# A change to a kernel

A Trainium2 kernel in Tile for eight cores. Each change is traced through the code before it is run; then its result is given, and at the end why.

## The inputs

From the reference program:

~~~python
kernel_name = 'mk_adaln_d1_jaxref_r4_faec64'
~~~

The reference program's inputs, by name, type and shape, before any split over the cores:

~~~text
L0_attn_x: bfloat16 [4, 1024, 1024]
L0_attn_wq_w: bfloat16 [1024, 1024]
L0_attn_wq_b: bfloat16 [1024]
L0_attn_wk_w: bfloat16 [1024, 256]
L0_attn_wk_b: bfloat16 [256]
L0_attn_wv_w: bfloat16 [1024, 256]
L0_attn_wv_b: bfloat16 [256]
L0_attn_wo_w: bfloat16 [1024, 1024]
L0_attn_wo_b: bfloat16 [1024]
L0_ffn_router_w: bfloat16 [4, 1024]
L0_ffn_A: bfloat16 [4, 16, 1024]
L0_ffn_B: bfloat16 [4, 1024, 16]
L0_c: bfloat16 [4, 1024]
L0_wmod: bfloat16 [1024, 6144]
~~~

## The kernel

This version passes the check below. Lines that stand in the diff are not repeated here, as marked.

~~~python
import contextlib
import math
import numpy as np
# ... lines 4 to 9 stand in the diff
ALU = mybir.AluOpType
AF = mybir.ActivationFunctionType
# ... lines 12 to 23 stand in the diff
    wq, wk, wv, wo = (ins["L0_attn_w%s_w" % k] for k in "qkvo")
    bq, bk, bv, bo = (ins["L0_attn_w%s_b" % k] for k in "qkvo")
# ... lines 26 to 45 stand in the diff
        ident = cst.tile([128, 128], F16, name="ident")
# ... lines 47 to 91 stand in the diff
        nc.vector.tensor_scalar_add(sil[:], sil[:], 1.0)
        nc.vector.reciprocal(sil[:], sil[:])
        silh = cst.tile([32, 128], F16, name="silh")
        nc.vector.tensor_mul(silh[:], sil[:], csb[:])
        tp = psM.tile([128, 32], F16, tag="m", name="tp")
        nc.tensor.transpose(tp[:], silh[:], ident[0:32, 0:32])
# ... lines 98 to 116 stand in the diff
        )
# ... lines 118 to 129 stand in the diff
            nc.vector.bn_stats(st[:, 1], src[:, 512:1024])
            mv = wrk.tile([128, 2], F32, name="mv", tag="mv")
            nc.vector.bn_aggr(mv[:], st[:].rearrange("p a b -> p (a b)"))
            lnv = wrk.tile([128, 1], F32, name="lnv", tag="lnv")
            nc.scalar.activation(lnv[:], mv[:, 1:2], AF.Ln, bias=epsv[:])
# ... lines 135 to 303 stand in the diff
            s = {}
            def o_transpose():
                ps = psM.tile([128, 8, 128], F16, tag="m", name="otp")
                for c in range(8):
                    nc.tensor.transpose(ps[:, c], osb[:, t, c * 128 : (c + 1) * 128], ident[:])
                s["oT"] = wrk.tile([128, 8, 128], F16, name="oT", tag="oT")
                nc.vector.tensor_copy(s["oT"][:], ps[:])
                s["x1"] = wrk.tile([128, 1024], F32, name="x1", tag="x1")
            def proj(nh):
                ps = psM.tile([128, 512], F32, tag="m", name="wops")
                for c in range(8):
                    nc.tensor.matmul(ps[:], s["oT"][:, c], wog[:, c, nh * 512 : (nh + 1) * 512], start=(c == 0), stop=(c == 7))
                nc.vector.tensor_add(s["x1"][:, nh * 512 : (nh + 1) * 512], ps[:], xb[:, t, nh * 512 : (nh + 1) * 512])
            def ln2():
                s["xh"] = wrk.tile([128, 1024], F16, name="xh2", tag="xh2")
                layernorm(s["x1"][:], s["xh"][:])
            def h_transpose():
                ps = psM.tile([128, 8, 128], F16, tag="m", name="htp")
                for c in range(8):
                    nc.tensor.transpose(ps[:, c], s["xh"][:, c * 128 : (c + 1) * 128], ident[:])
                s["hT"] = wrk.tile([128, 8, 128], F16, name="hT2", tag="hT2")
                nc.vector.tensor_copy(s["hT"][:], ps[:])
            def mid():
                ps = psM.tile([128, 68], F32, tag="m", name="mips")
                for c in range(8):
                    nc.tensor.matmul(ps[:], s["hT"][:, c], ARM[:, c], start=(c == 0), stop=(c == 7))
                ml = wrk.tile([128, 72], F32, name="ml", tag="ml")
                nc.vector.memset(ml[:, 68:72], -3.0e38)
                nc.vector.tensor_add(ml[:, 0:68], ps[:], abias[:])
                top = wrk.tile([128, 8], F32, name="top", tag="top")
                nc.vector.max(top[:], ml[:, 64:72])
                nm = wrk.tile([128, 1], F32, name="nm", tag="nm")
                nc.vector.tensor_scalar_mul(nm[:], top[:, 0:1], -1.0)
                ex = wrk.tile([128, 4], F32, name="ex", tag="ex")
                nc.scalar.activation(ex[:], ml[:, 64:68], AF.Exp, bias=nm[:])
                gt = wrk.tile([128, 4, 1], F32, name="gt", tag="gt")
                gs = wrk.tile([128, 1], F32, name="gs", tag="gs")
                nc.vector.scalar_tensor_tensor(
                    gt[:].rearrange("p e o -> p (e o)"), ml[:, 64:68], top[:, 1:2], ex[:], ALU.is_ge, ALU.mult, accum_out=gs[:]
                )
                nc.vector.reciprocal(gs[:], gs[:])
                mg = wrk.tile([128, 4, 16], F16, name="mg", tag="mg")
                nc.vector.scalar_tensor_tensor(
                    mg[:], ml[:, 0:64].rearrange("p (e r) -> p e r", r=16), gs[:], gt[:].to_broadcast([128, 4, 16]), ALU.mult, ALU.mult
                )
                ps2 = psM.tile([64, 128], F16, tag="m", name="mgps")
                nc.tensor.transpose(ps2[:], mg[:].rearrange("p e r -> p (e r)"), ident[:])
                s["mg"] = wrk.tile([64, 128], F16, name="mgT", tag="mgT")
                nc.vector.tensor_copy(s["mg"][:], ps2[:])
            def delta(nh):
                ps = psM.tile([128, 512], F32, tag="m", name="dps")
# ... lines 355 to 380 stand in the diff
~~~

## The check

Each version is built for the chip and then run in the instruction-level simulator with its race detector on. The run must end, and the outputs must be finite and agree with the reference within bounds. A version can fail by a data race, a semaphore race, a deadlock, NaN or inf, wrong values, a read of memory that it has not written, or a refusal by the build. The simulator fills memory that was never written with NaN and refuses most reads of bytes that still belong to an earlier tile. Tile gives a tile its slot at its first write; tiles of one tag take their slots in the order in which the code first writes them, while other ready work may be reordered; a deadlock over slots is found when the kernel is built.

## Change 1, to the kernel above

~~~diff
--- before.py
+++ after.py
@@ -4,6 +4,7 @@
 import concourse.bass as bass
 import concourse.tile as tile
 from concourse import mybir
+from concourse.libnrt import PhysicalAddress, get_dma_mask_from_physical, logical_to_physical_core_id
 F32 = mybir.dt.float32
 F16 = mybir.dt.float16
 BF16 = mybir.dt.bfloat16
@@ -12,12 +13,19 @@
 AX = mybir.AxisListType
 PSUM = bass.MemoryType.PSUM
 EXP_SHIFT = -72.0
-CHUNKS = [(0, 256), (256, 256)]
+CHUNKS = [(0, 256), (256, 128), (384, 128)]
+ENGINES_SAME, ENGINES_CROSS = 16, 8
 def input_shard_spec():
     return {
-        "L0_attn_x": (("core_a", "core_b"), None, None),
+        "L0_attn_x": (("core_a", "core_b"), "hbm", None),
         "L0_wmod": (None, ("core_a", "core_b", "hbm")),
     }
+def _peer(arm, rank):
+    phys = logical_to_physical_core_id(arm.logical - arm.logical % 8 + rank, arm.node_id_4)
+    me = int(arm) % 128
+    pa = PhysicalAddress.from_phys(phys, node_id=arm.node_id_4)
+    mask = get_dma_mask_from_physical(me, phys)
+    return {"pid": pa.pnc, "routing_id": pa.rid, "dma_engine_mask": mask}, bin(mask).count("1")
 def kernel(tc, ins, outs):
     nc = tc.nc
     x, wmod, cin = ins["L0_attn_x"], ins["L0_wmod"], ins["L0_c"]
@@ -26,20 +34,50 @@
     router, A, B = ins["L0_ffn_router_w"], ins["L0_ffn_A"], ins["L0_ffn_B"]
     out = outs[0][:, :, :].rearrange("b s d -> (b s) d")
     groups = [list(range(8))]
+    pool_only = [mybir.EngineType.Pool]
     pid = nc.partition_id()
-    half = pid % 2
     batch = pid // 2
     with (
         tc.sbuf_pool(name="cst", bufs=1) as cst,
         tc.sbuf_pool(name="wrk", bufs=2) as wrk,
-        tc.sbuf_pool(name="ppool", bufs=6) as ppool,
+        tc.sbuf_pool(name="ppool", bufs=10) as ppool,
         tc.tile_pool(name="psS", bufs=3, space=PSUM) as psS,
         tc.tile_pool(name="psO", bufs=1, space=PSUM) as psO,
         tc.tile_pool(name="psM", bufs=1, space=PSUM) as psM,
+        tc.tile_pool(name="dram", bufs=1, space=bass.MemoryType.DRAM) as dram,
         contextlib.ExitStack() as stack,
     ):
         early_cm = tc.sbuf_pool(name="early", bufs=1)
         early = early_cm.__enter__()
+        csb = cst.tile([32, 128], BF16, name="csb")
+        nc.sync.dma_start(csb[:], cin[:, :].rearrange("b (c p) -> (b c) p", p=128))
+        wm = early.tile([128, 8, 768], BF16, name="wm")
+        wmv = wmod[:, :].rearrange("(c p) n -> p c n", p=128)
+        for k in range(4):
+            nc.sync.dma_start(wm[:, 2 * k : 2 * k + 2], wmv[:, 2 * k : 2 * k + 2])
+        xs = cst.tile([128, 4, 1024], BF16, name="xs")
+        xrows = x[0].rearrange("(t p) d -> p t d", p=128)
+        for t in range(4):
+            nc.sync.dma_start(xs[:, t], xrows[:, t])
+        wks = cst.tile([128, 8, 256], BF16, name="wks")
+        nc.sync.dma_start(wks[:], wk[:, :].rearrange("(c p) n -> p c n", p=128))
+        wqs = cst.tile([128, 8, 1024], BF16, name="wqs")
+        wqv = wq[:, :].rearrange("(c p) n -> p c n", p=128)
+        nc.sync.dma_start(wqs[:, :, 0:512], wqv[:, :, 0:512])
+        wvs = cst.tile([128, 8, 256], BF16, name="wvs")
+        nc.sync.dma_start(wvs[:], wv[:, :].rearrange("(c p) n -> p c n", p=128))
+        nc.sync.dma_start(wqs[:, :, 512:1024], wqv[:, :, 512:1024])
+        wos = cst.tile([128, 8, 1024], BF16, name="wos")
+        wov = wo[:, :].rearrange("(cc j f d) n -> j d cc f n", cc=2, j=4, f=4)
+        for j in range(4):
+            for i in range(2):
+                nc.sync.dma_start(wos[32 * j : 32 * j + 32, 4 * i : 4 * i + 4], wov[j, :, i])
+        arows = cst.tile([68, 1024], BF16, name="arows")
+        nc.sync.dma_start(arows[0:64, :], A[:, :, :].rearrange("e r d -> (e r) d"))
+        nc.sync.dma_start(arows[64:68, :], router[:, :])
+        bsb = cst.tile([128, 8, 4, 16], BF16, name="bsb")
+        for e in range(4):
+            nc.sync.dma_start(bsb[:, :, e], B[e].rearrange("(c p) r -> p c r", p=128))
         ident_d = nc.inline_tensor(np.eye(128, dtype=np.float32))
         identf = cst.tile([128, 128], F32, name="identf")
         nc.gpsimd.dma_start(identf[:], ident_d[:])
@@ -47,45 +85,27 @@
         nc.vector.tensor_copy(ident[:], identf[:])
         identb = cst.tile([128, 128], BF16, name="identb")
         nc.vector.tensor_copy(identb[:], identf[:])
+        brow = cst.tile([10, 128], BF16, name="brow")
+        nc.gpsimd.dma_start(
+            brow[0:8, :].rearrange("g (j d) -> g j d", j=4)[0:4], bq[0:512].rearrange("(j f d) -> f j d", j=4, f=4)
+        )
+        nc.gpsimd.dma_start(
+            brow[4:8, :].rearrange("g (j d) -> g j d", j=4), bq[512:1024].rearrange("(j f d) -> f j d", j=4, f=4)
+        )
+        nc.gpsimd.dma_start(brow[8:10, :], bk[:].rearrange("(g p) -> g p", p=128))
+        bvb = cst.tile([128, 256], BF16, name="bvb")
+        nc.gpsimd.dma_start(bvb[:], bv[:].unsqueeze(0).to_broadcast([128, 256]))
+        bob = cst.tile([128, 1024], BF16, name="bob")
+        nc.gpsimd.dma_start(bob[:], bo[:].unsqueeze(0).to_broadcast([128, 1024]))
         shift = cst.tile([128, 1], F32, name="shift")
         nc.vector.memset(shift[:], EXP_SHIFT)
         epsv = cst.tile([128, 1], F32, name="epsv")
         nc.vector.memset(epsv[:], 1e-5)
-        csb = cst.tile([32, 128], BF16, name="csb")
-        nc.sync.dma_start(csb[:], cin[:, :].rearrange("b (c p) -> (b c) p", p=128))
-        wm = early.tile([128, 8, 768], BF16, name="wm")
-        wmv = wmod[:, :].rearrange("(c p) n -> p c n", p=128)
-        nc.sync.dma_start(wm[:, 0:4], wmv[:, 0:4])
-        nc.sync.dma_start(wm[:, 4:8], wmv[:, 4:8])
-        xs = cst.tile([128, 8, 1024], BF16, name="xs")
-        xrows = x[0]
-        own = xrows[bass.ds(half * 512, 512), :].rearrange("(t p) d -> p t d", p=128)
-        oth = xrows[bass.ds(512 - half * 512, 512), :].rearrange("(t p) d -> p t d", p=128)
-        for t in range(4):
-            nc.sync.dma_start(xs[:, t], own[:, t])
-        for t in range(4):
-            nc.sync.dma_start(xs[:, 4 + t], oth[:, t])
-        wks = early.tile([128, 8, 256], BF16, name="wks")
-        nc.scalar.dma_start(wks[:], wk[:, :].rearrange("(c p) n -> p c n", p=128))
-        wvs = early.tile([128, 8, 256], BF16, name="wvs")
-        nc.scalar.dma_start(wvs[:], wv[:, :].rearrange("(c p) n -> p c n", p=128))
-        wqs = early.tile([128, 8, 1024], BF16, name="wqs")
-        nc.scalar.dma_start(wqs[:], wq[:, :].rearrange("(c p) n -> p c n", p=128))
-        brow = cst.tile([10, 128], BF16, name="brow")
-        nc.sync.dma_start(brow[0:8, :], bq[:].rearrange("(g p) -> g p", p=128))
-        nc.sync.dma_start(brow[8:10, :], bk[:].rearrange("(g p) -> g p", p=128))
-        bvb = cst.tile([128, 256], BF16, name="bvb")
-        nc.gpsimd.dma_start(bvb[:], bv[:].unsqueeze(0).to_broadcast([128, 256]))
-        bob = early.tile([128, 1024], BF16, name="bob")
-        nc.gpsimd.dma_start(bob[:], bo[:].unsqueeze(0).to_broadcast([128, 1024]))
-        wos = cst.tile([128, 8, 1024], BF16, name="wos")
-        nc.sync.dma_start(wos[:], wo[:, :].rearrange("(c p) n -> p c n", p=128))
-        arows = early.tile([68, 1024], BF16, name="arows")
-        nc.sync.dma_start(arows[0:64, :], A[:, :, :].rearrange("e r d -> (e r) d"))
-        nc.sync.dma_start(arows[64:68, :], router[:, :])
-        bsb = early.tile([128, 8, 4, 16], BF16, name="bsb")
-        for e in range(4):
-            nc.sync.dma_start(bsb[:, :, e], B[e].rearrange("(c p) r -> p c r", p=128))
+        mall = cst.tile([128, 8, 24], F32, name="mall")
+        KT = [cst.tile([128, 2, 512], F16, name="KT%d" % k) for k in range(2)]
+        V = [[cst.tile([128, 4, 4, 33], F16, name="V%d%d" % (k, i)) for i in range(2)] for k in range(2)]
+        land = dram.tile([3, 8, 128, 1024], BF16, name="land")
+        last = cst.tile([128, 8, 1024], BF16, name="last")
         sil = cst.tile([32, 128], F32, name="sil")
         nc.vector.tensor_scalar(sil[:], csb[:], -80.0, -1.0, ALU.max, ALU.mult)
         nc.scalar.activation(sil[:], sil[:], AF.Exp)
@@ -98,19 +118,21 @@
         silT = cst.tile([128, 4, 8], F16, name="silT")
         nc.vector.tensor_copy(silT[:].rearrange("p b c -> p (b c)"), tp[:])
         mps = psM.tile([128, 6, 4], F32, tag="m", name="mps")
-        for j in range(6):
-            for c in range(8):
+        for c in range(8):
+            for j in range(6):
                 nc.tensor.matmul(
                     mps[:, j, :], wm[:, c, j * 128 : (j + 1) * 128], silT[:, :, c],
-                    start=(c == 0), stop=(c == 7),
+                    start=(c == 0 and j == 0), stop=(c == 7 and j == 5),
                 )
         mloc = cst.tile([128, 24], F32, name="mloc")
         nc.vector.tensor_copy(mloc[:], mps[:].rearrange("p j b -> p (j b)"))
-        mall = cst.tile([128, 8, 24], F32, name="mall")
-        with tc.collective(replica_groups=groups, shared_outs=[mall[:]], sems=1) as cc:
-            (recv,) = cc.sems
-            inc = cc.remote_dma_broadcast_einops(mall[:], mloc[:], remote_sem=recv, repeat="R p f -> S p R f")
-            cc.wait_inc(recv, inc, acquire=[mall[:]])
+        cc = stack.enter_context(tc.collective(
+            replica_groups=groups, sems=9,
+            shared_outs=[mall[:], KT[1][:], V[1][0][:], V[1][1][:], land[:], last[:]],
+        ))
+        s_mod, s_k, s_v, s_y = cc.sems[0], cc.sems[1:3], cc.sems[3:5], cc.sems[5:9]
+        inc = cc.remote_dma_broadcast_einops(mall[:], mloc[:], remote_sem=s_mod, repeat="R p f -> S p R f")
+        cc.wait_inc(s_mod, inc, acquire=[mall[:]])
         mod = cst.tile([128, 48], F32, name="mod")
         nc.vector.tensor_copy(
             mod[:], mall[:].rearrange("p r (j b) -> p (r j) b", b=4)[:, :, bass.ds(batch, 1)].rearrange("p n b -> p (n b)")
@@ -118,12 +140,6 @@
         sa, ca, ga, sb, cb, gb = (mod[:, 8 * v : 8 * v + 8] for v in range(6))
         nc.vector.tensor_scalar_add(ca, ca, 1.0)
         nc.vector.tensor_scalar_add(cb, cb, 1.0)
-        sgn = cst.tile([128, 8], F32, name="sgn")
-        for g_ in (ga, gb):
-            nc.vector.tensor_scalar(sgn[:], g_, 0.0, 2.0, ALU.is_ge, ALU.mult)
-            nc.vector.tensor_scalar_add(sgn[:], sgn[:], -1.0)
-            nc.vector.tensor_mul(g_, g_, sgn[:])
-            nc.vector.scalar_tensor_tensor(g_, g_, 0.25, sgn[:], ALU.max, ALU.mult)
         def layernorm(src, dst):
             st = wrk.tile([128, 2, 6], F32, name="st", tag="st")
             nc.vector.bn_stats(st[:, 0], src[:, 0:512])
@@ -135,169 +151,207 @@
             rstd = wrk.tile([128, 1], F32, name="rstd", tag="rstd")
             nc.scalar.activation(rstd[:], lnv[:], AF.Exp, scale=-0.5)
             nc.vector.tensor_scalar(dst, src, mv[:, 0:1], rstd[:], ALU.subtract, ALU.mult)
-        hT = early.tile([128, 8, 1024], F16, name="hT")
-        for hf in range(2):
-            xh = wrk.tile([128, 4, 1024], F16, name="xh", tag="xh")
-            for t in range(4):
-                layernorm(xs[:, hf * 4 + t], xh[:, t])
-            for cp in range(4):
-                tps = psS.tile([128, 2, 512], F16, tag="s", name="tps")
-                for c2 in range(2):
-                    c = cp * 2 + c2
-                    for t in range(4):
-                        nc.tensor.transpose(tps[:, c2, t * 128 : (t + 1) * 128], xh[:, t, c * 128 : (c + 1) * 128], ident[:])
-                for c2 in range(2):
-                    c = cp * 2 + c2
-                    dst = hT[:, c, hf * 512 : (hf + 1) * 512]
-                    if c2 == 0:
-                        nc.vector.tensor_scalar(dst, tps[:, c2], ca[:, c : c + 1], sa[:, c : c + 1], ALU.mult, ALU.add)
-                    else:
-                        nc.scalar.activation(dst, tps[:, c2], AF.Identity, bias=sa[:, c : c + 1], scale=ca[:, c : c + 1])
+        hT = cst.tile([128, 8, 512], F16, name="hT")
+        xh = early.tile([128, 4, 1024], F16, name="xh")
+        for t in range(4):
+            layernorm(xs[:, t], xh[:, t])
+        for cp in range(4):
+            tps = psS.tile([128, 2, 512], F16, tag="s", name="tps")
+            for c2 in range(2):
+                c = cp * 2 + c2
+                for t in range(4):
+                    nc.tensor.transpose(tps[:, c2, t * 128 : (t + 1) * 128], xh[:, t, c * 128 : (c + 1) * 128], ident[:])
+            for c2 in range(2):
+                c = cp * 2 + c2
+                if c2 == 0:
+                    nc.vector.tensor_scalar(hT[:, c], tps[:, c2], ca[:, c : c + 1], sa[:, c : c + 1], ALU.mult, ALU.add)
+                else:
+                    nc.scalar.activation(hT[:, c], tps[:, c2], AF.Identity, bias=sa[:, c : c + 1], scale=ca[:, c : c + 1])
         bps = psM.tile([128, 10], BF16, tag="m", name="bps")
         nc.tensor.transpose(bps[:], brow[:], identb[0:10, 0:10])
         bcol = cst.tile([128, 10], F32, name="bcol")
         nc.vector.tensor_copy(bcol[:], bps[:])
-        KT = early.tile([128, 2, 1024], F16, name="KT")
-        KR = cst.tile([128, 8, 1024], F16, name="KR")
-        for cc_ in range(2):
-            for hf in range(2):
-                ps = psS.tile([128, 512], F32, tag="s", name="kps")
-                for c in range(8):
-                    nc.tensor.matmul(
-                        ps[:], wks[:, c, cc_ * 128 : (cc_ + 1) * 128], hT[:, c, hf * 512 : (hf + 1) * 512],
-                        start=(c == 0), stop=(c == 7),
-                    )
-                nc.vector.tensor_scalar_add(KT[:, cc_, hf * 512 : (hf + 1) * 512], ps[:], bcol[:, 8 + cc_ : 9 + cc_])
-            for j in range(4):
-                for f in range(4):
-                    nc.sync.dma_start(KR[32 * f : 32 * f + 32, cc_ * 4 + j, :], KT[32 * j : 32 * j + 32, cc_, :])
-        V = cst.tile([128, 8, 8, 33], F16, name="V")
-        nc.gpsimd.memset(V[:, :, :, 32:33], 1.0)
-        for rt in range(8):
-            ps = psS.tile([128, 8, 32], F32, tag="s", name="vps")
-            for c in range(8):
-                nc.tensor.matmul(
-                    ps[:].rearrange("p g d -> p (g d)"), hT[:, c, rt * 128 : (rt + 1) * 128], wvs[:, c, :],
-                    start=(c == 0), stop=(c == 7),
-                )
-            nc.vector.tensor_add(V[:, rt, :, 0:32], ps[:], bvb[:].rearrange("p (g d) -> p g d", d=32))
+        for i in range(2):
+            nc.gpsimd.memset(V[0][i][:, :, :, 32:33], 1.0)
         QT = cst.tile([128, 8, 512], F16, name="QT")
-        for g in range(8):
-            ps = psS.tile([128, 512], F32, tag="s", name="qps")
-            for c in range(8):
-                nc.tensor.matmul(
-                    ps[:], wqs[:, c, g * 128 : (g + 1) * 128], hT[:, c, 0:512],
-                    start=(c == 0), stop=(c == 7),
-                )
-            nc.vector.tensor_scalar_add(QT[:, g, :], ps[:], bcol[:, g : g + 1])
+        wqg = wqs[:].rearrange("p c (i j f d) -> p c i f j d", i=2, j=4, f=4)
+        wqp = cst.tile([128, 8, 8, 128], BF16, name="wqp")
+        def k_proj(i, pool, tag):
+            st = {}
+            def part(a):
+                if a == 0:
+                    st["ps"] = pool.tile([128, 512], F32, tag=tag, name="kps")
+                for c in range(4 * a, 4 * a + 4):
+                    nc.tensor.matmul(st["ps"][:], wks[:, c, i * 128 : (i + 1) * 128], hT[:, c], start=(c == 0), stop=(c == 7))
+                if a == 1:
+                    nc.vector.tensor_scalar_add(KT[0][:, i], st["ps"][:], bcol[:, 8 + i : 9 + i])
+            return [lambda: part(0), lambda: part(1), lambda: send_pair(KT[1][:, i], KT[0][:, i], s_k[i])]
+        def q_proj(g, pool, tag):
+            st = {}
+            def part(a):
+                if a == 0:
+                    nc.vector.tensor_copy(wqp[:, g].rearrange("p c (j d) -> p c j d", d=32), wqg[:, :, g // 4, g % 4])
+                    st["ps"] = pool.tile([128, 512], F32, tag=tag, name="qps")
+                for c in range(4 * a, 4 * a + 4):
+                    nc.tensor.matmul(st["ps"][:], wqp[:, g, c], hT[:, c], start=(c == 0), stop=(c == 7))
+                if a == 1:
+                    nc.vector.tensor_scalar_add(QT[:, g], st["ps"][:], bcol[:, g : g + 1])
+            return [lambda: part(0), lambda: part(1)]
+        def v_proj(i, pool, tag):
+            st = {}
+            def part(a):
+                if a == 0:
+                    st["ps"] = pool.tile([128, 4, 4, 32], F32, tag=tag, name="vps")
+                for t in range(2 * a, 2 * a + 2):
+                    for c in range(8):
+                        nc.tensor.matmul(
+                            st["ps"][:, t].rearrange("p j d -> p (j d)"), hT[:, c, t * 128 : (t + 1) * 128], wvs[:, c, i * 128 : (i + 1) * 128],
+                            start=(c == 0), stop=(c == 7),
+                        )
+                if a == 1:
+                    for t in range(4):
+                        nc.vector.tensor_add(
+                            V[0][i][:, t, :, 0:32], st["ps"][:, t], bvb[:, i * 128 : (i + 1) * 128].rearrange("p (j d) -> p j d", d=32)
+                        )
+            return [lambda: part(0), lambda: part(1), lambda: send_pair(V[1][i][:], V[0][i][:], s_v[i])]
+        def send_pair(dst, src, sem):
+            for arm in tc.SwitchCoreId(pool_only):
+                to, n = _peer(arm, (arm.logical % 8) ^ 1)
+                assert n == ENGINES_SAME
+                cc.remote_dma(dst, src, remote_sem=sem, **to)
+            cc.wait_inc(sem, ENGINES_SAME, acquire=[dst])
+        for step in k_proj(0, psS, "s") + q_proj(0, psS, "s") + v_proj(0, psS, "s"):
+            step()
+        wog = wos[:].bitcast(F16)
+        gabc = cst.tile([128, 1024], F32, name="gabc")
+        gw = cst.tile([128, 1024], F32, name="gw")
+        xb = cst.tile([128, 4, 1024], F32, name="xb")
+        ART = cst.tile([128, 8, 68], F16, name="ART")
+        ARM = cst.tile([128, 8, 68], F16, name="ARM")
+        abias = cst.tile([128, 68], F32, name="abias")
+        bg = cst.tile([128, 8, 64], F16, name="bg")
+        BG = cst.tile([64, 1024], F16, name="BG")
         gah = cst.tile([128, 8], F16, name="gah")
-        nc.vector.tensor_copy(gah[:], ga)
         sbh = cst.tile([128, 8], F16, name="sbh")
-        nc.vector.tensor_copy(sbh[:], sb)
-        gabc = cst.tile([128, 1024], F32, name="gabc")
-        for hf in range(2):
+        def gates():
+            sgn = cst.tile([128, 8], F32, name="sgn")
+            for g_ in (ga, gb):
+                nc.vector.tensor_scalar(sgn[:], g_, 0.0, 2.0, ALU.is_ge, ALU.mult)
+                nc.vector.tensor_scalar_add(sgn[:], sgn[:], -1.0)
+                nc.vector.tensor_mul(g_, g_, sgn[:])
+                nc.vector.scalar_tensor_tensor(g_, g_, 0.25, sgn[:], ALU.max, ALU.mult)
+            nc.vector.tensor_copy(gah[:], ga)
+            nc.vector.tensor_copy(sbh[:], sb)
+        def gate_rows(hf):
             ps = psM.tile([128, 512], F32, tag="m", name="gps")
             for k in range(4):
                 c = hf * 4 + k
                 nc.tensor.matmul(ps[:, k * 128 : (k + 1) * 128], gah[:, c : c + 1].to_broadcast([128, 128]), ident[:], start=True, stop=True)
             nc.vector.tensor_copy(gabc[:, hf * 512 : (hf + 1) * 512], ps[:])
-        wog = wos[:].bitcast(F16)
-        for c in range(8):
+        def gate_wo(c):
             nc.gpsimd.tensor_mul(wog[:, c], wos[:, c], gabc[:])
-        gw = cst.tile([128, 1024], F32, name="gw")
-        nc.gpsimd.tensor_mul(gw[:], bob[:], gabc[:])
-        ART = cst.tile([128, 8, 68], F16, name="ART")
-        ARM = cst.tile([128, 8, 68], F16, name="ARM")
-        for hf in range(2):
+        def a_rows(hf):
             ps = psM.tile([128, 4, 68], BF16, tag="m", name="aps")
             for k in range(4):
                 c = hf * 4 + k
                 nc.tensor.transpose(ps[:, k], arows[:, c * 128 : (c + 1) * 128], identb[0:68, 0:68])
             nc.vector.tensor_copy(ART[:, hf * 4 : hf * 4 + 4], ps[:])
-        for c in range(8):
-            nc.vector.tensor_scalar_mul(ARM[:, c], ART[:, c], cb[:, c : c + 1])
-        ps = psM.tile([128, 68], F32, tag="m", name="abps")
-        for c in range(8):
-            nc.tensor.matmul(ps[:], sbh[:, c : c + 1].to_broadcast([128, 128]), ART[:, c], start=(c == 0), stop=(c == 7))
-        abias = cst.tile([128, 68], F32, name="abias")
-        nc.vector.tensor_copy(abias[:], ps[:])
-        bg = early.tile([128, 8, 64], F16, name="bg")
-        for c in range(8):
-            nc.vector.tensor_scalar(bg[:, c], bsb[:, c].rearrange("p e r -> p (e r)"), gb[:, c : c + 1], 4.0, ALU.mult, ALU.mult)
-        ps = psM.tile([64, 8, 128], F16, tag="m", name="bgps")
-        for c in range(8):
-            nc.tensor.transpose(ps[:, c], bg[:, c], ident[:])
-        BG = cst.tile([64, 1024], F16, name="BG")
-        nc.vector.tensor_copy(BG[:], ps[:].rearrange("p c q -> p (c q)"))
+            for k in range(4):
+                c = hf * 4 + k
+                nc.vector.tensor_scalar_mul(ARM[:, c], ART[:, c], cb[:, c : c + 1])
+        def a_bias():
+            ps = psM.tile([128, 68], F32, tag="m", name="abps")
+            for c in range(8):
+                nc.tensor.matmul(ps[:], sbh[:, c : c + 1].to_broadcast([128, 128]), ART[:, c], start=(c == 0), stop=(c == 7))
+            nc.vector.tensor_copy(abias[:], ps[:])
+        def b_gate():
+            for c in range(8):
+                nc.vector.tensor_scalar(bg[:, c], bsb[:, c].rearrange("p e r -> p (e r)"), gb[:, c : c + 1], 4.0, ALU.mult, ALU.mult)
+        def b_rows():
+            ps = psM.tile([64, 8, 128], F16, tag="m", name="bgps")
+            for c in range(8):
+                nc.tensor.transpose(ps[:, c], bg[:, c], ident[:])
+            nc.vector.tensor_copy(BG[:], ps[:].rearrange("p c q -> p (c q)"))
+        def x_bias(t):
+            if t == 0:
+                nc.gpsimd.tensor_mul(gw[:], bob[:], gabc[:])
+            nc.gpsimd.tensor_add(xb[:, t], xs[:, t], gw[:])
         early_cm.__exit__(None, None, None)
         late = stack.enter_context(tc.sbuf_pool(name="late", bufs=1, reuse_waits="tile"))
         scale = 1.0 / math.sqrt(32.0)
         osb = late.tile([128, 4, 1024], F16, name="osb")
         ysb = late.tile([128, 4, 1024], BF16, name="ysb")
-        xb = late.tile([128, 4, 1024], F32, name="xb")
-        for t in range(4):
-            nc.gpsimd.tensor_add(xb[:, t], xs[:, t], gw[:])
-        def attention(q0, nq, steps):
+        def attention(q0, nq, steps, own_first):
             nqt, kpu = nq // 128, 512 // nq
-            units = [(g, kg, hp) for g in range(8) for kg in range(8 // kpu) for hp in range(2)]
+            per_g = 8 // kpu
+            pairs = [(g, kg) for g in range(8) for kg in range(per_g)]
+            if own_first:
+                h = per_g // 2
+                own = [(g, kg) for g in range(2) for kg in range(h)]
+                peer = [(g, kg) for g in range(2) for kg in range(h, per_g)]
+                score_order = own + peer + pairs[2 * per_g :]
+            else:
+                score_order = list(pairs)
+            pv_order = list(pairs)
             ptiles = {}
             otile = {}
-            def scores(u):
-                g, kg, hp = units[u]
+            done = set()
+            def scores(pr, hp):
+                g, kg = pr
                 sp = psS.tile([128, 2, kpu, nq], F32, tag="s", name="sp")
                 for kk in range(kpu):
-                    for f2 in range(2):
-                        f = hp * 2 + f2
+                    for j2 in range(2):
+                        j = hp * 2 + j2
                         kt = kg * kpu + kk
                         nc.tensor.matmul(
-                            sp[:, f2, kk, :],
-                            KR[32 * f : 32 * f + 32, g, kt * 128 : (kt + 1) * 128],
-                            QT[32 * f : 32 * f + 32, g, q0 : q0 + nq],
+                            sp[:, j2, kk, :],
+                            KT[kt // 4][32 * j : 32 * j + 32, g // 4, kt % 4 * 128 : (kt % 4 + 1) * 128],
+                            QT[32 * j : 32 * j + 32, g, q0 : q0 + nq],
                             start=True, stop=True,
                         )
-                return sp
-            def softexp(u, sp):
                 pt = ppool.tile([128, 2, kpu, nq], BF16, tag="p", name="pt")
                 nc.scalar.activation(pt[:], sp[:], AF.Exp, bias=shift[:], scale=scale)
-                ptiles[u] = pt
-            def pv(u):
-                g, kg, hp = units[u]
-                pt = ptiles.pop(u)
-                first = kg == 0 and hp == 0
-                last = kg == 8 // kpu - 1 and hp == 1
-                if first:
+                ptiles[pr, hp] = pt
+            def pv(pr):
+                g, kg = pr
+                if kg == 0:
                     otile[g] = psO.tile([128, nqt, 4, 33], F32, tag="o", name="ot")
                 ot = otile[g]
-                for kk in range(kpu):
-                    kt = kg * kpu + kk
-                    for f2 in range(2):
-                        f = hp * 2 + f2
-                        for t in range(nqt):
-                            nc.tensor.matmul(
-                                ot[:, t, f, :], pt[:, f2, kk, t * 128 : (t + 1) * 128], V[:, kt, g, :],
-                                start=(first and kk == 0 and f2 == 0 and t == 0),
-                                stop=(last and kk == kpu - 1 and f2 == 1 and t == nqt - 1),
-                            )
-                if last:
+                for hp in range(2):
+                    pt = ptiles.pop((pr, hp))
+                    for kk in range(kpu):
+                        kt = kg * kpu + kk
+                        for j2 in range(2):
+                            j = hp * 2 + j2
+                            for t in range(nqt):
+                                nc.tensor.matmul(
+                                    ot[:, t, j, :], pt[:, j2, kk, t * 128 : (t + 1) * 128], V[kt // 4][g // 4][:, kt % 4, j, :],
+                                    start=(kg == 0 and hp == 0 and kk == 0 and j2 == 0 and t == 0),
+                                    stop=(kg == per_g - 1 and hp == 1 and kk == kpu - 1 and j2 == 1 and t == nqt - 1),
+                                )
+                if kg == per_g - 1:
                     rl = wrk.tile([128, nqt, 4, 1], F32, name="rl", tag="rl")
                     nc.vector.reciprocal(rl[:], ot[:, :, :, 32:33])
                     t0 = q0 // 128
-                    for t in range(nqt):
-                        nc.vector.tensor_mul(
-                            osb[:, t0 + t, g * 128 : (g + 1) * 128].rearrange("p (f d) -> p f d", d=32),
-                            ot[:, t, :, 0:32], rl[:, t].to_broadcast([128, 4, 32]),
-                        )
-            n = len(units)
-            per = (n // 2 + 1 + len(steps) - 1) // max(len(steps), 1)
-            for p in range(n // 2 + 1):
-                if p < n // 2:
-                    for u in (2 * p, 2 * p + 1):
-                        softexp(u, scores(u))
-                if p > 0:
-                    pv(2 * p - 2)
-                    pv(2 * p - 1)
-                if steps and p % max(per, 1) == 0:
+                    nc.vector.tensor_mul(
+                        osb[:, t0 : t0 + nqt, g * 128 : (g + 1) * 128].rearrange("p t (j d) -> p t j d", d=32),
+                        ot[:, :, :, 0:32], rl[:].to_broadcast([128, nqt, 4, 32]),
+                    )
+            budget = 0.0
+            rate = len(steps) / (len(pairs) - 1)
+            for n, pr in enumerate(score_order):
+                scores(pr, 0)
+                scores(pr, 1)
+                for _ in range(2):
+                    if pv_order and pv_order[0] in done:
+                        pv(pv_order.pop(0))
+                done.add(pr)
+                budget += max(rate, 1.0)
+                while steps and budget >= 1.0:
                     steps.pop(0)()
+                    budget -= 1.0
+            while pv_order:
+                pv(pv_order.pop(0))
             while steps:
                 steps.pop(0)()
         def tail_steps(t):
@@ -355,26 +409,36 @@
                 nc.tensor.matmul(ps[:], s["mg"][:], BG[:, nh * 512 : (nh + 1) * 512], start=True, stop=True)
                 nc.vector.tensor_add(ysb[:, t, nh * 512 : (nh + 1) * 512], ps[:], s["x1"][:, nh * 512 : (nh + 1) * 512])
             return [o_transpose, lambda: proj(0), lambda: proj(1), ln2, h_transpose, mid, lambda: delta(0), lambda: delta(1)]
-        def send_step(q0, nq):
+        def send_step(t):
             def go():
-                t0, nt = q0 // 128, nq // 128
-                yall = late.tile([128, 8, nt, 1024], BF16, name="yall", tag="yall")
-                with tc.collective(replica_groups=groups, shared_outs=[yall[:]], sems=1) as cc:
-                    (recv,) = cc.sems
-                    n = 0
-                    for t in range(t0, t0 + nt):
-                        n += cc.remote_dma_broadcast_einops(yall[:, :, t - t0, :], ysb[:, t, :], remote_sem=recv, repeat="R p f -> S p R f")
-                    cc.wait_inc(recv, n, acquire=[yall[:]])
-                for t in range(t0, t0 + nt):
-                    nc.sync.dma_start(
-                        out.rearrange("(r t p) d -> t p r d", t=4, p=128)[t], yall[:, :, t - t0, :]
-                    )
+                dst = (lambda r: land[t, r]) if t < 3 else (lambda r: last[:, r])
+                whole = land[t] if t < 3 else last[:]
+                total = 3 * ENGINES_SAME + 4 * ENGINES_CROSS
+                for arm in tc.SwitchCoreId(pool_only):
+                    rank = arm.logical % 8
+                    if rank == 0:
+                        cc.wait_inc(s_y[t], total, acquire=[whole])
+                    else:
+                        to, n = _peer(arm, 0)
+                        assert n == (ENGINES_SAME if rank < 4 else ENGINES_CROSS)
+                        cc.remote_dma(dst(rank), ysb[:, t], remote_sem=s_y[t], **to)
+                with tc.If(pid == 0):
+                    ov = out.rearrange("(r t p) d -> t r p d", t=4, p=128)[t]
+                    nc.sync.dma_start(ov[0], ysb[:, t])
+                    for r in range(1, 8):
+                        nc.sync.dma_start(ov[r], dst(r))
             return go
-        steps = []
+        steps = k_proj(1, psM, "m")
+        steps = q_proj(1, psM, "m") + q_proj(2, psM, "m") + steps + v_proj(1, psM, "m")
+        for g in range(3, 8):
+            steps += q_proj(g, psM, "m")
+        steps += [gates, lambda: gate_rows(0), lambda: gate_rows(1)]
+        steps += [lambda c=c: gate_wo(c) for c in range(8)]
+        steps += [lambda: a_rows(0), lambda: a_rows(1), a_bias, b_gate, b_rows]
+        steps += [lambda t=t: x_bias(t) for t in range(4)]
         for q0, nq in CHUNKS:
-            attention(q0, nq, steps)
+            attention(q0, nq, steps, q0 == 0)
             for t in range(q0 // 128, (q0 + nq) // 128):
-                steps += tail_steps(t)
-            steps.append(send_step(q0, nq))
+                steps += tail_steps(t) + [send_step(t)]
         while steps:
             steps.pop(0)()
~~~

### Trace

1. Hunks, in order.
   - Imports `PhysicalAddress`, `get_dma_mask_from_physical` and `logical_to_physical_core_id`.
   - CHUNKS becomes 256, 128, 128 queries; x is also sharded over "hbm" on the sequence; `_peer` builds routing data.
   - ppool bufs 6 to 10; a DRAM pool is added; loads move into cst; wq, bq and wo are permuted on load.
   - `mps` loops c outermost with one start; one collective with 9 semaphores stays open, sharing mall, KT[1], V[1][0], V[1][1], land and last.
   - K and V are projected for 512 own rows and swapped with the peer; q/k/v projections and gate work become steps.
   - attention gets `score_order` and `pv_order`; KR is gone.
   - The result goes only to rank 0, through land (t < 3) and last (t = 3), on s_y[t].

2. Head layout. `wqg` splits columns as (i j f d), and group g takes i = g//4, f = g%4, so QT[32j+d, g] is query head 16i+4j+f. Its KV head is 4i+j, which is KT chunk i at partition 32j. `brow[0:4]` and `brow[4:8]` place bias (f, j d) the same way. osb column g*128+32j+d meets wos[32j+d, 4i+f], loaded from `wov[j, :, i]`. All four agree. Dropping KR is sound because K and Q now both start at partition 32j.

3. Sequence split. Core r holds batch r//2, half r%2, as 512 rows; its peer is r^1. kt 0..3 read KT[0] and V[0], kt 4..7 read KT[1] and V[1]. On odd ranks the key order is rotated, identically for K and V, and a softmax sum does not depend on it. Output row r*512 matches "(r t p)".

4. Is the ones column of V[1] ever written? The memset covers only `V[0][i][:, :, :, 32:33]`. But `send_pair(V[1][i][:], V[0][i][:], s_v[i])` sends all 33 columns, so the peer's ones land too.

5. PSUM flags. In `mps`, start is true only for c=0, j=0. That clears the bank's bits; the five other columns at c=0 find clear bits and overwrite, then c=1..7 add. The Trainium skill's PSUM page states this as the valid idiom for groups sharing a bank. `ot` does the same: 2*4*33*4 = 1056 bytes, one start per g. In `vps` each t group finishes before the next start, which clears bits, not data.

6. Banks. psS has 3 slots of 2 banks, psO 1, psM 1: eight. Could two row tiles hit one bank? sp[:, j2] is kpu*nq*4 = 2048 bytes for both nq = 256 and 128, so j2=0 and j2=1 own separate banks, and each bank sees one row tile per sp. The next use of a slot waits for the Exp.

7. Step pacing in chunk 0: 32 pairs; the steps count 2+2+3+3+10+3+8+5+4 = 40, rate 40/31 = 1.29.
   - n=0 and n=1 run q1's halves; scores (1,0) come at n=2, after QT[1].
   - n=2 and n=3 run q2 and the first half of k1; n=4 the second half; n=5 its send; n=6 both halves of v1; n=7 its send.
   - n=8 scores (2,0), with QT[2] written at n=3. q3 ends at n=9, needed at n=12. q7 ends near n=15; g=4 starts at n=16, when KT chunk 1 and V chunk 1 are ready.
   - After n=31 the budget total is 41.3, so all 40 have run.

   No projection is read before it is written. In the psM tag the two halves of each projection are adjacent in the list, so no other "m" tile falls between them.

8. ppool. Score order is (0,0)(0,1)(1,0)(1,1)(0,2)(0,3)(1,2)(1,3)... At n=4 live pairs are (1,0),(1,1),(0,2): 6 tiles. At n=5, 8 tiles before pv(0,2). At n=6, 8 before pv(0,3) and pv(1,0). The peak of 8 fits 10 slots. `pv_order` finishes each g before the next `ot`, so psO with one slot has no cycle. Later chunks are in order; chunk 1 has 18 steps at 18/15 over 16 pairs, chunk 2 has 9.

9. Semaphores. s_k[i] and s_v[i] each get one transfer, asserted 16 engines, and one wait for 16. s_y[t] gets ranks 1..3 at 16 and 4..7 at 8: 48+32 = 80 = `total`. Each semaphore is waited on once at its full sum, so no partial count satisfies a wait.

10. Could Pool waits form a ring between cores? Each core's `send_pair` issues its send in the switch before `cc.wait_inc`, and all cores share one program. Rank 0 blocks in s_y[t] only after ysb[:, t], which follows all K/V sends for those scores. Nothing any other rank sends depends on rank 0's later Pool work. No ring appears.

11. Races on landing buffers. KT[1], V[1], land and last are bufs=1 tiles with no local writer, so an early remote write overlaps nothing. Local reads follow `acquire=[dst]` or `acquire=[whole]`. The s_y acquire sits in rank 0's arm alone, and the `tc.If(pid == 0)` reads are only on that core. ysb is never rewritten while it is being sent. The tracking of acquires inside one arm is builder behaviour not printed.

12. Space, in bytes per partition.
   - cst: xs 8192, wks and wvs 8192, wqs 16384, wos 16384, hT 8192, QT 8192, wqp 16384, xb 16384, last 16384, gabc and gw 8192, KT 4096, V 4224, ART/ARM/abias/bg/BG 5536, arows/bsb/bob/bvb 5632, mall 768, identities, csb and brow 1536, small tiles 1344: 146016.
   - wrk 11264 x 2 = 22528; ppool 20480; early 12288+8192 = 20480, against late 16384.
   - Total 209504 against about 208 KiB. It fits with about 3,300 left.

13. Lifetimes and names. wm and xh alone stay in early, and their last readers precede the exit. hT, wqs, wks, wvs, bob, arows, bsb and bg moved to cst, since deferred steps read them. `gates` alters ga and gb in place after mod is filled, before gate_rows and b_gate. `gate_wo` precedes any proj step.

14. Operands. The merged `tensor_mul` has three free dims (t, j, d) with ot its sole PSUM input. The wqp copy has c, j, d. Pool touches SBUF only. The DMAs keep a contiguous last dim and no cast.

15. `out` is now written only under `pid == 0`, where before every core wrote it. Are the other cores' copies compared? No printed line says which core's output the check reads. The deliberate gather fits a rank 0 read, but this stays open.

16. Weighing. Layout, flags, slots, counts and space all close. The riskiest new access is the read of KT[1]/V[1], closed by `cc.wait_inc(sem, ENGINES_SAME, acquire=[dst])`. What remains is the rank-0-only output and builder handling of the long collective and its arms. The forecast is that it passes.

Verdict before the run: it passes the check (chance of passing: 73 in 100).

### Result

The version passed the check.

## Why change 1 passed

A near version failed with a data race:

~~~text
concourse.bass_interp.WorkerRaceCondition: Worker process crashed during simulation: 1 (exit code 1), 2 (exit code 1), 3 (exit code 1), 4 (exit code 1), 5 (exit code 1), 6 (exit code 1), 7 (exit code 1), 8 (exit code 1)
Worker 1 raised bass_rust.RaceCondition: Multi-core race on V10_184: prior op issued by core 0, current op issued by core 1 (detected on core 0)
WRITE(V10_184) without proper synchronization with prior op WRITE(V10_184) which is core 0 Pool instruction #13, but this WRITE is only synchronized with core 0 Pool instructions through #4.
[cut]
~~~

From that version to this one:

~~~diff
--- before.py
+++ after.py
@@ -172,7 +172,6 @@
         bcol = cst.tile([128, 10], F32, name="bcol")
         nc.vector.tensor_copy(bcol[:], bps[:])
-        for k in range(2):
-            for i in range(2):
-                nc.gpsimd.memset(V[k][i][:, :, :, 32:33], 1.0)
+        for i in range(2):
+            nc.gpsimd.memset(V[0][i][:, :, :, 32:33], 1.0)
         QT = cst.tile([128, 8, 512], F16, name="QT")
         wqg = wqs[:].rearrange("p c (i j f d) -> p c i f j d", i=2, j=4, f=4)
~~~

The place that could most easily break is the landing tile V[1][0]. `cc.remote_dma(dst, src, remote_sem=sem, **to)` lets the peer write it at a time that this core does not choose. The rule that decides comes from the message: a remote write must be ordered after every earlier write of those bytes on the receiving core.

The near version ran `nc.gpsimd.memset(V[k][i][:, :, :, 32:33], 1.0)` for k = 0 and 1. V10 is the name given at k=1, i=0. The message reports core 1's WRITE of it, detected on core 0, against core 0's Pool instruction #13. The only line by which core 1 writes core 0's V10 is the remote DMA in `send_pair`, the only Pool instruction of core 0 that writes its own V10 is that memset, and the version without it passes. Core 1 was synchronized only through #4. The memset stands after the collective is entered, and no line tells the peer that it has finished. `acquire=[dst]` gives no help, because it only makes this core's own later accesses wait for the count.

The passing version keeps only `V[0][i]` in that memset, so V[1] has no local writer left to order. Its ones column still arrives, because `send_pair(V[1][i][:], V[0][i][:], s_v[i])` sends all 33 columns of a tile whose column 32 was set locally. KT[1], land and last have no local writer either.

On a chip. No chip run of this version is shown, and a pass in the simulator leaves that open.

The trace in hindsight. The forecast was right. Steps 4 and 11 decided it: the ones column arrives by the send, and the landing tiles have "no local writer". Step 16 named the read of V[1] as the riskiest access; the near version broke on a write.

Step 1 is false: "wq, bq and wo are permuted on load". wq is loaded plainly through `wqv`; the copy into `wqp` permutes it.

Step 10 is false: "Rank 0 blocks in s_y[t]". By default `cc.wait_inc` executes nothing, and later accesses of `whole` wait.

Step 13 is loose in "wm and xh alone stay in early": xh was a tile of wrk before, and the change moves it into early.

The counts hold: 40 steps, 80 increments, 8 live pt tiles and 209504 bytes.

Step 11's doubt about arms and step 15's about rank 0 as sole writer of `out` were left open; the pass settles both for this check.

To carry over. When a change makes a tile the target of a peer's remote write, list every local write of its bytes after the collective is entered, fills of constant columns included. Order each before the peer's send, or place it after the `cc.wait_inc` with `acquire=[dst]`, or let the sent data carry it.
